# A change to a kernel

A Trainium2 kernel in raw Bass. Each change is traced through the code before it is run; then its result is given, and at the end why.

## The inputs

From the reference program:

~~~python
kernel_name = 'mk_prb_d1_jaxref_r8_4a0a99'
_drawn_inputs = setup_inputs
def setup_inputs(seed: int=0):
    np.random.seed(seed)
    _w = jnp.asarray
    def _L0_attn_setup():
        import jax, jax.numpy as jnp
        import numpy as np
        import math
        B, T, D = (4, 512, 128)
        H, DK, DV, C = (8, 128, 128, 64)
        def _rms_norm(x, eps=1e-06):
            return x * jax.lax.rsqrt(jnp.mean(x * x, axis=-1, keepdims=True) + eps)
        key = jax.random.key(seed)
        ks = jax.random.split(key, 7)
        s = 0.02
        return {'x': jax.random.normal(ks[0], (B, T, D), jnp.float32), 'Wq': jax.random.normal(ks[1], (H * DK, D), jnp.float32) * s, 'Wk': jax.random.normal(ks[2], (H * DK, D), jnp.float32) * s, 'Wv': jax.random.normal(ks[3], (H * DV, D), jnp.float32) * s, 'Wg': jax.random.normal(ks[4], (H, D), jnp.float32) * s, 'bg': jnp.full((H,), 3.0, jnp.float32), 'Wo': jax.random.normal(ks[5], (D, H * DV), jnp.float32) * s, 'qk_gain': jnp.asarray(4.0, jnp.float32)}
    _L0_attn_in = _L0_attn_setup()
    def _L0_ffn_setup():
        import jax, jax.numpy as jnp
        import numpy as np
        N, T, D = (4, 512, 128)
        NUM_EXPERTS = 8
        EXPERT_CAP = 2.0
        MLP_RATIO = 4
        HIDDEN = MLP_RATIO * D
        key = jax.random.key(seed)
        k1, k2, k3, k4 = jax.random.split(key, 4)
        x = jax.random.normal(k1, (N, T, D), dtype=jnp.float32)
        gate_w = jax.random.truncated_normal(k2, -2.0, 2.0, (D, NUM_EXPERTS), dtype=jnp.float32) * 0.02
        w1 = jax.random.normal(k3, (NUM_EXPERTS, D, HIDDEN), dtype=jnp.float32) * 0.02
        w2 = jax.random.normal(k4, (NUM_EXPERTS, HIDDEN, D), dtype=jnp.float32) * 0.02
        return {'x': x, 'gate_w': gate_w, 'w1': w1, 'w2': w2}
    _L0_ffn_in = _L0_ffn_setup()
    _d = {'L0_attn_x': _L0_attn_in['x'], 'L0_attn_Wq': _L0_attn_in['Wq'], 'L0_attn_Wk': _L0_attn_in['Wk'], 'L0_attn_Wv': _L0_attn_in['Wv'], 'L0_attn_Wg': _L0_attn_in['Wg'], 'L0_attn_bg': _L0_attn_in['bg'], 'L0_attn_Wo': _L0_attn_in['Wo'], 'L0_attn_qk_gain': _L0_attn_in['qk_gain'], 'L0_ffn_gate_w': _L0_ffn_in['gate_w'], 'L0_ffn_w1': _L0_ffn_in['w1'], 'L0_ffn_w2': _L0_ffn_in['w2']}
    _x0 = _d['L0_attn_x']
    _d['L0_attn_x'] = jax.random.normal(jax.random.fold_in(jax.random.key(seed), 1), (8, 256, 128), dtype=_x0.dtype)
    del _x0
    return _d
def setup_inputs(seed=0):
    import zlib
    import numpy as np
    out = dict(_drawn_inputs(seed))
    spreads = {'L0_attn_bg': (3.0, 0.6)}
    factors = {'L0_attn_Wg': 35.011, 'L0_ffn_gate_w': 8.0, 'L0_ffn_w1': 8.0, 'L0_ffn_w2': 8.0}
    for name, (base, spread) in spreads.items():
        noise = np.random.default_rng([zlib.crc32(name.encode()), seed]).standard_normal(out[name].shape)
        drawn = base * np.exp(spread * noise) if base else spread * noise
        out[name] = jnp.asarray(drawn.astype(out[name].dtype))
    for name, factor in factors.items():
        out[name] = (out[name] * factor).astype(out[name].dtype)
    return out
~~~

## The kernel

This version passes the check below. Parts that the changes do not touch are left out, as marked.

~~~python
import math
import concourse.bass as bass
from concourse import mybir
from contextlib import ExitStack
def norm_attention_and_expert_choice_ffn_kernel(
    nc: bass.Bass,
    x: bass.AP,
    Wq: bass.AP,
    Wk: bass.AP,
    Wv: bass.AP,
    Wg: bass.AP,
    bg: bass.AP,
    Wo: bass.AP,
    qk_gain: bass.AP,
    gate_w: bass.AP,
    w1: bass.AP,
    w2: bass.AP,
    out: bass.AP,
):
    fp32 = mybir.dt.float32
    fp32r = mybir.dt.float32r
    fp16 = mybir.dt.float16
# ... lines 23 to 25 left out
    ALU = mybir.AluOpType
    ACT = mybir.ActivationFunctionType
    AX = mybir.AxisListType
    ds = bass.ds
    P = 128
    B, T, D = x.shape
    HT = T // P
    NT = B * HT
    H = Wg.shape[0]
    C = 64
    G = 4
    GW = G * P
    E = gate_w.shape[1]
    F = w1.shape[2]
    FT = F // P
    K = 2 * T // E
    BP = B * K // P
    TOPS = 8
    LN_EPS, RMS_EPS = 1e-5, 1e-6
    NEG = -1.0e30
    UNIT = 2.0 * P
    assert D == P and HT == 2 and T == 4 * C and H == 2 * G and 2 * K == P and B * E == 64 and E == H
    def bc(ap, *shape):
        return ap.broadcast_to(list(shape))
    ctx = ExitStack()
    with ctx:
        def sb(name, shape, dt=fp32):
            return ctx.enter_context(nc.sbuf_tensor(name, shape, dt))
        def sem(name):
            return ctx.enter_context(nc.semaphore(name))
        def sems(name, n):
            return [sem(f"{name}{i}") for i in range(n)]
        bank = [ctx.enter_context(nc.psum_tensor(f"bank{i}", [P, 512], fp32)) for i in range(8)]
# ... lines 59 to 76 left out
        xT_all = front.enter_context(nc.sbuf_tensor("xT_all", [P, B, 2, T], fp32r))
        proj_w = front.enter_context(nc.sbuf_tensor("proj_w", [P, 3, 2, H * P], fp32r))
        left = front.enter_context(nc.sbuf_tensor("left", [B * E, T], fp32))
        emask = front.enter_context(nc.sbuf_tensor("emask", [B * E, E], fp32))
        with ExitStack() as c1:
            def sb1(name, shape, dt=fp32):
                return c1.enter_context(nc.sbuf_tensor(name, shape, dt))
            def sem1(name):
                return c1.enter_context(nc.semaphore(name))
# ... lines 86 to 125 left out
            DVE_TILES = 11
# ... lines 127 to 138 left out
            steps += ["q0", "q1", "k0", "k1", "xTh0", "xTl0", "xTh1", "xTl1", "xTh2", "xTl2", "xTh3", "xTl3"]
            steps += ["z", "zn", "za", "gmax", "gsh", "logg", "gsum", "ginv", "probs", "n0", "n1", "decay", "left"]
            for n, name in enumerate(steps):
                dve_at[name] = n + 1
            @block.sync
            def _(sp):
                x_v = x.rearrange("b (h p) d -> p (b h) d", p=P)
                for m in range(4):
                    sp.dma_start(x_in[:, 4 * m:4 * m + 4, :], x_v[:, 4 * m:4 * m + 4, :]).then_inc(load_x[m], 16)
                sp.dma_start(wq_in[:, :, :], Wq.rearrange("(h p) d -> p h d", p=P)).then_inc(load_q, 16)
                sp.dma_start(wk_in[:, :, :], Wk.rearrange("(h p) d -> p h d", p=P)).then_inc(load_k, 16)
                sp.dma_start(wo_in[:, :], Wo).then_inc(load_o, 16)
                sp.dma_start(wv_in[:, :, :], Wv.rearrange("(h p) d -> p h d", p=P)).then_inc(load_v, 16)
                for loaded in (*load_x, load_q, load_k, load_o, load_v):
                    sp.wait_ge(loaded, 16)
                sp.wait_ge(load_s, 64)
# ... lines 155 to 157 left out
                def done(ins):
                    nonlocal n
                    n += 1
                    ins.then_inc(made, 1)
                    pool.wait_ge(made, n)
# ... lines 163 to 191 left out
                def done(name, ins):
                    nonlocal n
                    n += 1
                    assert act_at[name] == n, name
                    ins.then_inc(a, 1)
# ... lines 197 to 200 left out
                def weight_hi(w, j):
                    name = f"{'qk'[w]}{j}"
                    act.wait_ge(pe_s, pe_at[name])
                    done(name, act.activation(proj_w[:, w, 0, j * GW:(j + 1) * GW], bank[2 + 2 * w + j][:, :], ACT.Copy))
# ... lines 205 to 234 left out
            def _(pe):
                n = 0
                def done(name, ins):
                    nonlocal n
                    n += 1
                    assert pe_at[name] == n, name
                    ins.then_inc(pe_s, 1)
# ... lines 242 to 282 left out
                BH = B * H
                pe.matmul(bank[5][:, 0:BH], later[:, :], by_tile[:, 0], start=True, stop=True)
                pe.matmul(bank[5][:, BH:2 * BH], later[:, :], by_tile[:, 0], start=True, stop=False)
                done("decay", pe.matmul(bank[5][:, BH:2 * BH], whole[:, :], by_tile[:, 1], start=False, stop=True))
                pe.wait_ge(d, dve_at["probs"])
                for t in range(HT):
# ... lines 289 to 292 left out
            def _(dve):
                n = 0
                def done(name, ins):
                    nonlocal n
                    n += 1
                    assert dve_at[name] == n, (name, n)
                    ins.then_inc(d, 1)
                def after(name):
                    dve.wait_ge(d, dve_at[name])
# ... lines 302 to 322 left out
                done("score_c", dve.tensor_scalar(score_c[:, :], gain_in[:, :], 1.0 / (math.sqrt(P) * UNIT * UNIT), None,
                                                  ALU.mult))
                dve.wait_ge(a, act_at["rs"])
                done("nw1", dve.tensor_tensor(nw[:, :], rs[:, :], rs[:, :], ALU.mult))
                after("nw1")
                done("nw2", dve.tensor_tensor(nw[:, :], nw[:, :], var[:, :], ALU.mult))
                after("nw2")
                done("nw3", dve.tensor_scalar(nw[:, :], nw[:, :], -0.5, 1.5, ALU.mult, ALU.add))
                after("nw3")
                done("rstd", dve.tensor_tensor(rstd[:, :], rs[:, :], nw[:, :], ALU.mult))
                after("rstd")
                done("shift", dve.scalar_tensor_tensor(out=shift[:, :], in0=mv[:, :, 0], scalar=-1.0, in1=rstd[:, :],
                                                       op0=ALU.mult, op1=ALU.mult))
                for t in range(DVE_TILES):
                    done(f"xn{t}", dve.tensor_scalar(xn[:, t, :], x_in[:, t, :], mv[:, t, 0:1], rstd[:, t:t + 1],
                                                     ALU.subtract, ALU.mult))
                for w, name in enumerate("qk"):
                    for j in range(2):
                        dve.wait_ge(a, act_at[f"{name}{j}"])
                        cols = slice(j * GW, (j + 1) * GW)
                        done(f"{name}{j}", dve.tensor_tensor(proj_w[:, w, 1, cols], bank[2 + 2 * w + j][:, :],
                                                             proj_w[:, w, 0, cols].bitcast(fp32), ALU.subtract))
                for m in range(4):
                    dve.wait_ge(a, act_at[f"xT{m}"])
                    src = xT[:, m * 512:(m + 1) * 512].rearrange("p (b t) -> p b t", b=2)
                    hi, lo = xT_all[:, 2 * m:2 * m + 2, 0, :], xT_all[:, 2 * m:2 * m + 2, 1, :]
                    done(f"xTh{m}", dve.tensor_copy(hi, src))
                    after(f"xTh{m}")
                    done(f"xTl{m}", dve.tensor_tensor(lo, src, hi.bitcast(fp32), ALU.subtract))
                dve.wait_ge(pe_s, pe_at["logits"])
                lg = bank[2][:, 0:NT * (H + E)].rearrange("p (t c) -> p t c", t=NT)
                done("z", dve.tensor_tensor(z[:, :, :], lg[:, :, 0:H], bc(bg_in[:, :].unsqueeze(1), P, NT, H), ALU.add))
                after("z")
                done("zn", dve.tensor_scalar(zn[:, :, :], z[:, :, :], -1.0, 0.0, ALU.mult, ALU.max))
                after("zn")
                done("za", dve.scalar_tensor_tensor(out=za[:, :, :], in0=zn[:, :, :], scalar=2.0, in1=z[:, :, :],
                                                    op0=ALU.mult, op1=ALU.add))
                done("gmax", dve.tensor_reduce(gmax[:, :], lg[:, :, H:H + E], AX.X, ALU.max))
                after("gmax")
                done("gsh", dve.tensor_tensor(gsh[:, :, :], lg[:, :, H:H + E], bc(gmax[:, :].unsqueeze(2), P, NT, E),
                                              ALU.subtract))
                dve.wait_ge(a, act_at["zln"])
                done("logg", dve.tensor_tensor(logg[:, :, :], za[:, :, :], zn[:, :, :], ALU.add))
                dve.wait_ge(a, act_at["gexp"])
                done("gsum", dve.reduce_sum(gsum[:, :], gsh[:, :, :], AX.X))
                after("gsum")
                done("ginv", dve.reciprocal(ginv[:, :], gsum[:, :]))
                after("ginv")
                done("probs", dve.tensor_tensor(
                    probs[:, :, :, :].rearrange("p h b e -> p b h e"),
                    gsh[:, :, :].rearrange("p (b h) e -> p b h e", h=HT),
                    bc(ginv[:, :].rearrange("p (b h) -> p b h", h=HT).unsqueeze(3), P, B, HT, E), ALU.mult))
                for j in range(2):
                    dve.wait_ge(a, act_at[f"n{j}"])
                    cols = slice(j * GW, (j + 1) * GW)
                    done(f"n{j}", dve.tensor_tensor(proj_w[:, 2, 1, cols], bank[3 + j][:, :],
                                                    proj_w[:, 2, 0, cols].bitcast(fp32), ALU.subtract))
                dve.wait_ge(a, act_at["decay3"])
                flat = decay[:, :, :, :].rearrange("p b h k -> p (b h k)")
                done("decay", dve.tensor_scalar(flat, flat, cross_c[:, 0:1], None, ALU.mult))
                dve.wait_ge(pe_s, pe_at["probsT"])
                done("left", dve.tensor_copy(left[:, :], bank[6][0:B * E, 0:T]))
                assert n == len(steps)
        NB = 4
        FIND = 6
        with ExitStack() as c2:
            def sb2(name, shape, dt=fp32):
                return c2.enter_context(nc.sbuf_tensor(name, shape, dt))
            def sem2(name):
                return c2.enter_context(nc.semaphore(name))
            def sems2(name, n):
                return [sem2(f"{name}{i}") for i in range(n)]
            xs = sb2("xs", [P, 2, T], fp32r)
            top = sb2("top", [B * E, 2, K])
            top_i = sb2("top_i", [B * E, K], u32)
            best = sb2("best", [B * E, TOPS])
            best_i = sb2("best_i", [B * E, TOPS], u32)
            left_next = sb2("left_next", [B * E, T])
            top_t = sb2("top_t", [B * E, 2, K])
            qk = [sb2(f"qk{i}", [P, NB, GW]) for i in range(2)]
            junk = sb2("junk", [P, NB, G, P])
            ssq = [sb2(f"ssq{i}", [P, NB * G]) for i in range(2)]
            ms = sb2("ms", [P, NB * G])
            eps_c = sb2("eps_c", [P, NB * G])
            three_c = sb2("three_c", [P, NB * G])
            lms = sb2("lms", [P, NB * G])
            r0 = sb2("r0", [P, NB * G])
            nt = sb2("nt", [P, NB * G])
            vS = [sb2(f"vS{i}", [P, HT, GW]) for i in range(2)]
            qT = sb2("qT", [P, 2, G, T], fp16)
            kT = sb2("kT", [P, 2, G, T], fp16)
            sc = sb2("sc", [P, G * HT, C])
            ex = sb2("ex", [P, G * HT, C])
            smax = sb2("smax", [P, G * HT])
            ssum = sb2("ssum", [P, G * HT])
            sinv = sb2("sinv", [P, G * HT])
            AT = sb2("AT", [P, G, 3, P])
            s_zero = sem2("s_zero")
            xs_loaded = sem2("xs_loaded")
            experts_s = sem2("experts_loaded")
            pj = sems2("projected", 6)
            sq = sems2("squared", NB)
            raw = sems2("raw_copied", NB)
            vcp = sems2("v_copied", 2)
            mean = sems2("mean_sq", 2)
            lnm = sems2("ln_mean", 2)
            rsq = sems2("rsqrt", 2)
            newt = sem2("newton")
            nrm = sems2("normalised", 2)
            tr = sems2("transposed", NB)
            hi_s = sems2("hi_copied", NB)
            lo_s = sems2("lo_copied", NB)
            cross_s = sems2("cross_scores", 2)
            diag_s = sem2("chunk_scores")
            masked = sem2("masked")
            maxed = sem2("maxed")
            shifted = sem2("shifted")
            exped = sem2("exped")
            summed = sem2("summed")
            inverted = sem2("inverted")
            attn_s = sem2("attn_ready")
            ta = sem2("attn_turned")
            at_s = sem2("attn_T_copied")
            crossed = sems2("cross_weights", 2)
            av = sem2("weighted_values")
            summed_out = sem2("residual_added")
            topk = sem2("topk")
            slots = sem2("slots_turned")
            PJB = [bank[0], bank[1], bank[6]]
            TRB = [bank[2], bank[3]]
            DB, XB, OB = bank[4], bank[5], bank[7]
            block = c2.enter_context(nc.Block())
            @block.sync
            def _(sp):
                src = xT_all[:, :, :, :].bitcast(fp32).rearrange("p b c t -> p b (c t)")
                dst = xs[:, :, :].bitcast(fp32).rearrange("p c t -> p (c t)")
                sp.dma_start(dst, src[:, 2, :]).then_inc(xs_loaded, 16)
                sp.dma_start(w1_in[:, :, :], w1.rearrange("e d f -> d e f")).then_inc(experts_s, 16)
                sp.dma_start(w2_in[:, :, :], w2.rearrange("e (f p) d -> p (e f) d", p=P)).then_inc(experts_s, 16)
                with sp.Fori(3, B) as b:
                    sp.wait_ge(pj[5], 2 * b)
                    sp.dma_start(dst, src[:, ds(b, 1), :].rearrange("p o t -> p (o t)")).then_inc(xs_loaded, 16)
                sp.wait_ge(xs_loaded, 16 * (B - 2))
                sp.wait_ge(experts_s, 32)
            @block.tensor
            def _(pe):
                def project(b, g, k, fresh=False):
                    u = 2 * b + g
                    if isinstance(b, int) and b < 2:
# ... lines 472 to 483 left out
                    mm.then_inc(pj[k], 1)
                def turn(b, g, k, fresh=False):
                    u = 2 * b + g
                    pe.wait_ge(nrm[k // 2], u + 1)
                    if k >= 2:
                        pe.wait_ge(lo_s[k - 2], u + 1)
                    elif not fresh:
                        pe.wait_ge(lo_s[k + 2], u)
                    for h in range(G):
                        mm = pe.transpose(TRB[k % 2][:, h * P:(h + 1) * P], qk[g][:, k, h * P:(h + 1) * P], ident[:, :])
                    mm.then_inc(tr[k], 1)
                PARTS = ((1, 0), (0, 1), (0, 0))
                def cross(b, g, n, fresh=False):
                    u = 2 * b + g
                    if n == 0:
# ... lines 499 to 511 left out
                    mm.then_inc(cross_s[n], 1)
                def chunk(b, g, fresh=False):
                    if not fresh:
                        pe.wait_ge(at_s, 2 * b + g)
                    for h in range(G):
                        for t in range(HT):
                            for c in range(2):
                                o = t * P + c * C
                                for m, (a_, b_) in enumerate(PARTS):
                                    mm = pe.matmul(DB[c * C:(c + 1) * C, (h * HT + t) * C:(h * HT + t + 1) * C],
                                                   qT[:, a_, h, o:o + C], kT[:, b_, h, o:o + C],
                                                   start=(m == 0), stop=(m == 2))
                    mm.then_inc(diag_s, 1)
                def turn_attn(b, g):
                    pe.wait_ge(attn_s, 2 * b + g + 1)
                    for h in range(G):
                        mm = pe.transpose(DB[:, h * P:(h + 1) * P], ex[:, h * HT:(h + 1) * HT, :].rearrange("p t s -> p (t s)"),
                                          ident[:, :])
                    mm.then_inc(ta, 1)
                def values(b, g, h, fresh=False):
                    u = 2 * b + g
                    if h == 0:
                        pe.wait_ge(at_s, u + 1)
                        pe.wait_ge(crossed[1], u + 1)
                        pe.wait_ge(vcp[1], u + 1)
                        if g == 0 and not fresh:
                            pe.wait_ge(summed_out, b)
                    for n, (blk, src, dst) in enumerate(((0, 0, 0), (2, 0, 1), (1, 1, 1))):
                        mm = pe.matmul(OB[:, dst * D:(dst + 1) * D], AT[:, h, blk, :],
                                       vS[g][:, src, h * P:(h + 1) * P], start=(g == 0 and h == 0 and n == 0),
                                       stop=(g == 1 and h == G - 1 and n > 0), skip_group_check=True)
                    if h == G - 1:
                        mm.then_inc(av, 1)
                def step(b, g, first=False, last=False, fresh1=False):
                    nb, ng = (b, 1) if g == 0 else (b + 1, 0)
                    pb, pg = (b, 0) if g == 1 else (b - 1, 1)
                    turn(b, g, 0, first)
                    if not last:
                        project(nb, ng, 0)
                    turn(b, g, 1, first)
                    if not last:
                        project(nb, ng, 1)
                    turn(b, g, 2)
                    if not last:
                        project(nb, ng, 2)
                    if not first:
                        turn_attn(pb, pg)
                    turn(b, g, 3)
                    if not last:
                        project(nb, ng, 3)
                        project(nb, ng, 4)
                    if not first:
                        for h in range(G):
                            values(pb, pg, h, fresh1)
                    if not last:
                        project(nb, ng, 5)
                    cross(b, g, 0, first)
                    chunk(b, g, first)
                    cross(b, g, 1)
                for k in range(6):
                    project(0, 0, k, fresh=True)
                step(0, 0, first=True)
                step(0, 1, fresh1=True)
                step(1, 0)
                with pe.Fori(1, B - 1) as j:
                    step(j, 1)
                    step(j + 1, 0)
                step(B - 1, 1, last=True)
                pe.wait_ge(topk, FIND * (K // TOPS) + 3)
                pe.transpose(bank[0][:, 0:B * E], top[:, :, :].rearrange("p a k -> p (a k)"), ident[0:B * E, 0:B * E])
                pe.transpose(bank[0][:, 64:64 + B * E], top_t[:, :, :].rearrange("p a k -> p (a k)"),
                             ident[0:B * E, 0:B * E]).then_inc(slots, 1)
                turn_attn(B - 1, 1)
                for h in range(G):
                    values(B - 1, 1, h)
            @block.scalar
            def _(act):
                def square(b, g, k, fresh=False):
                    u = 2 * b + g
                    act.wait_ge(pj[k], u + 1)
                    if not fresh:
                        act.wait_ge(sq[k], u)
                        act.wait_ge(nrm[k // 2], u - 1)
                    for h in range(G):
                        ins = act.activation(junk[:, k, h, :], PJB[k % 3][:, h * P:(h + 1) * P], ACT.Square,
                                             accum_out=ssq[g][:, k * G + h:k * G + h + 1])
                    ins.then_inc(sq[k], 1)
                def rsqrt(b, g, t):
                    u = 2 * b + g
                    cols = slice(t * 2 * G, (t + 1) * 2 * G)
                    act.wait_ge(mean[t], u + 1)
                    act.activation(lms[:, cols], ms[:, cols], ACT.Ln, scale=1.0 / P).then_inc(lnm[t], 1)
                    act.wait_ge(lnm[t], u + 1)
                    act.activation(r0[:, cols], lms[:, cols], ACT.Exp, scale=-0.5).then_inc(rsq[t], 1)
                def hi(b, g, k):
                    dst = (qT, kT)[k % 2][:, 0, :, (k // 2) * P:(k // 2 + 1) * P]
                    act.wait_ge(tr[k], 2 * b + g + 1)
                    act.activation(dst, TRB[k % 2][:, :].rearrange("p (h t) -> p h t", h=G), ACT.Copy)\
                       .then_inc(hi_s[k], 1)
                def value(b, g, t, fresh=False):
                    u = 2 * b + g
                    act.wait_ge(pj[NB + t], u + 1)
                    if not fresh:
                        act.wait_ge(av, u - 1)
                    act.activation(vS[g][:, t, :], PJB[1 + t][:, :], ACT.Copy).then_inc(vcp[t], 1)
                def exps(b, g):
                    act.wait_ge(shifted, 2 * b + g + 1)
                    act.activation(ex[:, :, :], sc[:, :, :], ACT.Exp).then_inc(exped, 1)
                def attn_T(b, g):
                    act.wait_ge(ta, 2 * b + g + 1)
                    for t in range(HT):
                        for c in range(2):
                            rows = slice(c * C, (c + 1) * C)
                            ins = act.activation(AT[rows, :, t, rows],
                                                 DB[t * C:(t + 1) * C, :].rearrange("p (h c) -> p h c", h=G)[:, :, rows],
                                                 ACT.Copy)
                    ins.then_inc(at_s, 1)
                def step(b, g, first=False, last=False, fresh=False):
                    nb, ng = (b, 1) if g == 0 else (b + 1, 0)
                    pb, pg = (b, 0) if g == 1 else (b - 1, 1)
                    hi(b, g, 0)
                    if not first:
                        exps(pb, pg)
                    if not last:
                        square(nb, ng, 0, fresh)
                    hi(b, g, 1)
                    if not last:
                        square(nb, ng, 1, fresh)
                        rsqrt(nb, ng, 0)
                    if not first:
                        attn_T(pb, pg)
                    hi(b, g, 2)
                    hi(b, g, 3)
                    if not last:
                        square(nb, ng, 2, fresh)
                        square(nb, ng, 3, fresh)
                        value(nb, ng, 0, fresh)
                        rsqrt(nb, ng, 1)
                        value(nb, ng, 1, fresh)
# ... lines 651 to 661 left out
                with act.Fori(1, B - 1) as j:
                    step(j, 1)
                    step(j + 1, 0)
                step(B - 1, 1, last=True)
                exps(B - 1, 1)
                attn_T(B - 1, 1)
# ... lines 668 to 678 left out
                    pool.tensor_tensor(ms[:, cols], ssq[g][:, cols], eps_c[:, cols], ALU.add).then_inc(mean[t], 1)
                    n0 = 8 * u + 4 * t
                    pool.wait_ge(rsq[t], u + 1)
                    pool.tensor_tensor(nt[:, cols], r0[:, cols], r0[:, cols], ALU.mult).then_inc(newt, 1)
                    pool.wait_ge(newt, n0 + 1)
                    pool.tensor_tensor(nt[:, cols], nt[:, cols], ms[:, cols], ALU.mult).then_inc(newt, 1)
                    pool.wait_ge(newt, n0 + 2)
                    pool.tensor_tensor(nt[:, cols], three_c[:, cols], nt[:, cols], ALU.subtract).then_inc(newt, 1)
                    pool.wait_ge(newt, n0 + 3)
                    pool.tensor_tensor(nt[:, cols], nt[:, cols], r0[:, cols], ALU.mult).then_inc(newt, 1)
                    pool.wait_ge(newt, n0 + 4)
                    pool.wait_ge(raw[2 * t + 1], u + 1)
                    rows = qk[g][:, 2 * t:2 * t + 2, :].rearrange("p k (h d) -> p (k h) d", h=G)
                    pool.tensor_tensor(rows, rows, bc(nt[:, cols].unsqueeze(2), P, 2 * G, P), ALU.mult)\
                        .then_inc(nrm[t], 1)
                with pool.Fori(0, B) as b:
                    for g in range(2):
                        for t in range(HT):
                            normalise(b, g, t)
            @block.vector
            def _(dve):
                def raw_copy(b, g, k):
                    dve.wait_ge(sq[k], 2 * b + g + 1)
                    dve.tensor_copy(qk[g][:, k, :], PJB[k % 3][:, :]).then_inc(raw[k], 1)
                def lo(b, g, k):
                    cols = slice((k // 2) * P, (k // 2 + 1) * P)
                    w = (qT, kT)[k % 2]
                    dve.wait_ge(hi_s[k], 2 * b + g + 1)
                    dve.tensor_tensor(w[:, 1, :, cols], TRB[k % 2][:, :].rearrange("p (h t) -> p h t", h=G),
                                      w[:, 0, :, cols], ALU.subtract).then_inc(lo_s[k], 1)
                def softmax_shift(b, g):
                    u = 2 * b + g
                    dve.wait_ge(diag_s, u + 1)
                    dve.scalar_tensor_tensor(out=sc[:, :, :], in0=DB[:, :].rearrange("p (h s) -> p h s", s=C),
                                             scalar=score_c[:, 0:1], in1=bc(causal[:, :].unsqueeze(1), P, G * HT, C),
                                             op0=ALU.mult, op1=ALU.add).then_inc(masked, 1)
                    dve.wait_ge(masked, u + 1)
                    dve.tensor_reduce(smax[:, :], sc[:, :, :], AX.X, ALU.max).then_inc(maxed, 1)
                    dve.wait_ge(maxed, u + 1)
                    dve.tensor_tensor(sc[:, :, :], sc[:, :, :], bc(smax[:, :].unsqueeze(2), P, G * HT, C),
                                      ALU.subtract).then_inc(shifted, 1)
                def softmax_norm(b, g):
                    u = 2 * b + g
                    dve.wait_ge(exped, u + 1)
                    dve.reduce_sum(ssum[:, :], ex[:, :, :], AX.X).then_inc(summed, 1)
                    dve.wait_ge(summed, u + 1)
                    dve.reciprocal(sinv[:, :], ssum[:, :]).then_inc(inverted, 1)
                    dve.wait_ge(inverted, u + 1)
                    dve.tensor_tensor(ex[:, :, :], ex[:, :, :], bc(sinv[:, :].unsqueeze(2), P, G * HT, C), ALU.mult)\
                       .then_inc(attn_s, 1)
                def cross_weights(b, g, n):
                    dve.wait_ge(cross_s[n], 2 * b + g + 1)
                    src = XB[:, :].rearrange("p (h t) -> p h t", h=2)
                    heads = slice(2 * n, 2 * n + 2)
                    ends = XB[0:C, :].rearrange("p (h k t) -> p h k t", h=2, t=C)[:, :, 0:4:3, :]
                    dve.tensor_scalar(AT[0:C, heads, 0:2, C:P], ends, cross_c[0:C, 0:1], None, ALU.mult)
                    w = decay[:, ds(b, 1), g * G + 2 * n:g * G + 2 * n + 2, :].rearrange("p o h k -> p (o h) k")
                    dve.tensor_tensor(AT[:, heads, 2, :].rearrange("p h (k t) -> p h k t", k=2),
                                      src[:, :, C:3 * C].rearrange("p h (k t) -> p h k t", k=2),
                                      bc(w.unsqueeze(3), P, 2, 2, C), ALU.mult).then_inc(crossed[n], 1)
                def residual(b):
                    dve.wait_ge(av, 2 * b + 2)
                    rows = x_in[:, ds(HT * b, HT), :].rearrange("p h d -> p (h d)")
                    dve.tensor_tensor(rows, rows, OB[:, 0:T], ALU.add).then_inc(summed_out, 1)
                def find(r):
                    n = FIND * r
                    if not isinstance(r, int) or r:
                        dve.wait_ge(topk, n)
                    dve.max(best[:, :], left[:, :]).then_inc(topk, 1)
                    dve.wait_ge(topk, n + 1)
                    dve.max_index(best_i[:, :], best[:, :], left[:, :]).then_inc(topk, 1)
                    dve.match_replace(left_next[:, :], best[:, :], left[:, :], -1.0).then_inc(topk, 1)
                    dve.tensor_copy(top[:, 0, ds(r * TOPS, TOPS)], best[:, :]).then_inc(topk, 1)
                    dve.wait_ge(topk, n + 3)
                    dve.tensor_copy(top_i[:, ds(r * TOPS, TOPS)], best_i[:, :]).then_inc(topk, 1)
                    dve.tensor_copy(left[:, :], left_next[:, :]).then_inc(topk, 1)
                def tokens_of_slots():
                    done = FIND * (K // TOPS)
                    dve.wait_ge(topk, done)
                    dve.tensor_copy(top[:, 1, :], top[:, 0, :]).then_inc(topk, 1)
                    dve.tensor_copy(top_t[:, 0, :], top_i[:, :]).then_inc(topk, 1)
                    dve.tensor_copy(top_t[:, 1, :], top_i[:, :]).then_inc(topk, 1)
                    dve.wait_ge(topk, done + 3)
                    dve.tensor_tensor(
                        tok_spread[:, :].rearrange("p (e k) -> p e k", e=E), bc(top_t[:, 0, :].unsqueeze(1), B * E, E, K),
                        bc(emask[:, :].unsqueeze(2), B * E, E, K), ALU.mult).then_inc(topk, 1)
                def slot_rows():
                    dve.wait_ge(slots, 1)
                    for dst, at in ((slot_gate, 0), (slot_tok, 64)):
                        for odd in range(2):
                            rows = slice(odd * K, (odd + 1) * K)
                            src = bank[0][rows, at:at + B * E].rearrange("p (bp o e) -> p o e bp", o=2, e=E)[:, odd]
                            dve.tensor_scalar(dst[rows, :, :], src, float(T * odd * (at > 0)), None, ALU.add)
                def step(b, g, first=False, last=False):
                    nb, ng = (b, 1) if g == 0 else (b + 1, 0)
                    pb, pg = (b, 0) if g == 1 else (b - 1, 1)
                    if not first:
                        softmax_shift(pb, pg)
                    lo(b, g, 0)
                    if not first:
                        softmax_norm(pb, pg)
                    lo(b, g, 1)
                    if not last:
                        raw_copy(nb, ng, 0)
                    if not last:
                        raw_copy(nb, ng, 1)
                    if not first:
                        cross_weights(pb, pg, 1)
                    lo(b, g, 2)
                    lo(b, g, 3)
                    if not last:
                        raw_copy(nb, ng, 2)
                        raw_copy(nb, ng, 3)
                    if g == 1:
                        find(b)
                    if g == 0 and not first:
                        residual(pb)
                    if last:
                        tokens_of_slots()
                    cross_weights(b, g, 0)
                dve.wait_ge(s_zero, 4)
                for k in range(NB):
                    raw_copy(0, 0, k)
                step(0, 0, first=True)
                step(0, 1)
                step(1, 0)
                with dve.Fori(1, B - 1) as j:
                    step(j, 1)
                    step(j + 1, 0)
                step(B - 1, 1, last=True)
                softmax_shift(B - 1, 1)
                cross_weights(B - 1, 1, 1)
                softmax_norm(B - 1, 1)
                slot_rows()
                residual(B - 1)
        front.close()
        with ExitStack() as c3:
            def sb3(name, shape, dt=fp32):
                return c3.enter_context(nc.sbuf_tensor(name, shape, dt))
            def sem3(name):
                return c3.enter_context(nc.semaphore(name))
            def sems3(name, n):
                return [sem3(f"{name}{i}") for i in range(n)]
            NSLOT = B * K
            onehot = [sb3(f"onehot{i}", [P, HT, E * K], fp16) for i in range(2)]
            picked = sb3("picked", [P, 2, E, NSLOT], fp32r)
            tok_bc = [sb3(f"tok_bc{i}", [P, E * K], fp16) for i in range(2)]
# ... lines 826 to 851 left out
            ACC = bank[0:4]
            UPB = [bank[4], bank[5]]
            YB = [bank[6], bank[7]]
# ... lines 855 to 857 left out
            def _(sp):
                for m in range(4):
                    sp.wait_ge(res_s, m + 1)
                    sp.dma_start(out_v[:, 4 * m:4 * m + 4, :], x_in[:, 4 * m:4 * m + 4, :]).then_inc(out_s, 16)
                sp.wait_ge(out_s, 64)
            @block.tensor
            def _(pe):
                def ask(j, k, first=False):
                    if not first:
                        pe.wait_ge(spread, 2 * j + k - 1)
                    pe.matmul(bank[k][:, :], pick_b[:, ds(2 * j + k, 1), :].rearrange("p o t -> p (o t)"),
                              tok_spread[:, :], start=True, stop=True).then_inc(asked, 1)
                def gather(j, k, first=False):
                    b = 2 * j + k
                    pe.wait_ge(hot, b + 1)
                    if not first:
                        pe.wait_ge(gath_l, b - 1)
                    for n, (rows, t) in enumerate(((xn_l, 0), (xn_l, 1), (xn_h, 0), (xn_h, 1))):
                        mm = pe.matmul(bank[2 + k][:, :], rows[:, ds(HT * b + t, 1), :].rearrange("p o d -> p (o d)"),
                                       onehot[k][:, t, :], start=(n == 0), stop=(n == 3))
                    mm.then_inc(gath, 1)
# ... lines 879 to 890 left out
                def ups(e, par, j):
                    pe.wait_ge(w1l_s[par], j + 1)
                    for f in range(FT):
                        if f >= 2:
                            pe.wait_ge(gelu[f - 2], e + 1)
                        elif not isinstance(e, int) or e:
                            pe.wait_ge(gelu[f + 2], e)
                        for n, (a_, b_) in enumerate(((1, 0), (0, 1), (0, 0))):
                            mm = pe.matmul(UPB[f % 2][:, :], w1_hl[par][:, a_, f * P:(f + 1) * P],
                                           picked[:, b_, ds(e, 1), :].rearrange("p o s -> p (o s)"),
                                           start=(n == 0), stop=(n == 2))
                        mm.then_inc(up[f], 1)
                def downs(e, par, j):
                    pe.wait_ge(gelu[FT - 1], e + 1)
                    if not isinstance(e, int) or e >= 2:
                        pe.wait_ge(gated, e - 1)
                    for s in range(BP):
                        for f in range(FT):
                            mm = pe.matmul(YB[par][:, s * D:(s + 1) * D], hid[par][:, f, s * P:(s + 1) * P],
                                           w2_in[:, ds(FT * e + f, 1), :].rearrange("p o d -> p (o d)"), start=(f == 0), stop=(f == FT - 1))
                    mm.then_inc(down, 1)
                def scatter(e, par, first=False):
                    pe.wait_ge(y_lo, e + 1)
                    pe.wait_ge(back_s, BP * e + BP)
                    for s in range(BP):
                        for n in (1, 0):
                            mm = pe.matmul(ACC[s][:, :], y_hl[par][:, n, s, :], back[par][:, s, :],
                                           start=(first and n == 1), stop=True, skip_group_check=True)
                    mm.then_inc(scat, 1)
# ... lines 920 to 945 left out
            def _(act):
                def copy_tokens(j, k, first=False):
                    act.wait_ge(asked, 2 * j + k + 1)
                    if not first:
                        act.wait_ge(hot, 2 * j + k - 1)
                    act.activation(tok_bc[k][:, :], bank[k][:, :], ACT.Copy).then_inc(spread, 1)
                def gathered_hi(j, k):
                    b = 2 * j + k
                    act.wait_ge(gath, b + 1)
                    act.activation(picked[:, 0, :, ds(K * b, K)], bank[2 + k][:, :].rearrange("p (e s) -> p e s", e=E),
                                   ACT.Copy).then_inc(gath_h, 1)
                for k in range(2):
# ... lines 958 to 962 left out
                for k in range(2):
                    gathered_hi(B // 2 - 1, k)
                def gelus(j, first=False):
                    for par in range(2):
                        e = 2 * j + par
                        for f in range(FT):
                            act.wait_ge(up[f], e + 1)
                            if f == 0 and not first:
                                act.wait_ge(down, e - 1)
                            act.activation(hid[par][:, f, :], UPB[f % 2][:, :], ACT.Gelu_apprx_tanh)\
                               .then_inc(gelu[f], 1)
# ... lines 974 to 980 left out
            def _(pool):
                for e in range(2):
                    pool.tensor_copy(w1_hl[e][:, 0, :], w1_in[:, e, :]).then_inc(w1h_s[e], 1)
                    pool.wait_ge(w1h_s[e], 1)
                    pool.tensor_tensor(w1_hl[e][:, 1, :], w1_in[:, e, :], w1_hl[e][:, 0, :].bitcast(fp32),
                                       ALU.subtract).then_inc(w1l_s[e], 1)
            @block.vector
            def _(dve):
                def split_w1(par, j):
                    dve.wait_ge(up[FT - 1], 2 * j + par - 1)
                    src = w1_in[:, ds(2 * j + par, 1), :].rearrange("p o f -> p (o f)")
                    dve.tensor_copy(w1_hl[par][:, 0, :], src).then_inc(w1h_s[par], 1)
                    dve.wait_ge(w1h_s[par], j + 1)
                    dve.tensor_tensor(w1_hl[par][:, 1, :], src, w1_hl[par][:, 0, :].bitcast(fp32),
                                      ALU.subtract).then_inc(w1l_s[par], 1)
                def onehots(j, k, first=False):
                    b = 2 * j + k
                    dve.wait_ge(spread, b + 1)
                    if not first:
                        dve.wait_ge(gath, b - 1)
                    for t in range(HT):
                        ins = dve.tensor_scalar(onehot[k][:, t, :], tok_bc[k][:, :], tok_col[:, t:t + 1], None,
                                                ALU.is_equal)
                    ins.then_inc(hot, 1)
                def gathered_lo(j, k):
                    b = 2 * j + k
                    dve.wait_ge(gath_h, b + 1)
                    dve.tensor_tensor(picked[:, 1, :, ds(K * b, K)],
                                      bank[2 + k][:, :].rearrange("p (e s) -> p e s", e=E),
                                      picked[:, 0, :, ds(K * b, K)].bitcast(fp32), ALU.subtract).then_inc(gath_l, 1)
                for k in range(2):
                    onehots(0, k, first=True)
# ... lines 1013 to 1016 left out
                for k in range(2):
                    gathered_lo(B // 2 - 1, k)
                def expert(e, par, j, peel=False, last=False):
                    for s in range(BP):
                        if s == 0 and not peel:
                            dve.wait_ge(scat, e - 1)
                        dve.tensor_scalar(back[par][:, s, :], tok_row[:, :],
                                          slot_tok[:, ds(e, 1), s:s + 1].rearrange("p o k -> p (o k)"), None,
                                          ALU.is_equal).then_inc(back_s, 1)
                    if not last:
                        split_w1(par, j + 1)
                    dve.wait_ge(down, e + 1)
                    dve.tensor_tensor(y[par][:, :, :], YB[par][:, :].rearrange("p (s d) -> p s d", s=BP),
                                      bc(slot_gate[:, ds(e, 1), :].rearrange("p o s -> p (o s)").unsqueeze(2), P, BP, D),
                                      ALU.mult).then_inc(gated, 1)
                    dve.wait_ge(gated, e + 1)
# ... lines 1033 to 1041 left out
                for par in range(2):
                    expert(E - 2 + par, par, E // 2 - 1, last=True)
                for m in range(4):
                    dve.wait_ge(moe_t, m + 1)
# ... lines 1046 to 1048 left out
_INS = ['L0_attn_x', 'L0_attn_Wq', 'L0_attn_Wk', 'L0_attn_Wv', 'L0_attn_Wg', 'L0_attn_bg', 'L0_attn_Wo',
        'L0_attn_qk_gain', 'L0_ffn_gate_w', 'L0_ffn_w1', 'L0_ffn_w2']
_OUTS = [((8, 256, 128), 'float32')]
def kernel(**inputs):
# ... lines 1053 to 1055 left out
    from concourse.bass_utils import run_bass_kernel_spmd as _run
    nc = _bacc.Bacc("TRN2", target_bir_lowering=False, num_devices=1)
    arrays, args = {}, []
    for name in _INS:
# ... lines 1060 to 1063 left out
        args.append(nc.dram_tensor(f"in_{name}_dram", a.shape, _mybir.dt.from_np(a.dtype), kind="ExternalInput").ap())
    for i, (shape, dtype) in enumerate(_OUTS):
        dt = _mybir.dt.from_np(_np.dtype(dtype))
        args.append(nc.dram_tensor(f"out_{i}_dram", shape, dt, kind="ExternalOutput").ap())
# ... lines 1068 to 1072 left out
~~~

## The check

Each version is built for the chip and then run in the instruction-level simulator with its race detector on. The run must end, and the outputs must be finite and agree with the reference within bounds. A version can fail by a data race, a semaphore race, a deadlock, NaN or inf, wrong values, a read of memory that it has not written, or a refusal by the build. The simulator fills memory that was never written with NaN and refuses most reads of bytes that still belong to an earlier tile.

## Change 1, to the kernel above

~~~diff
--- before.py
+++ after.py
@@ -397,6 +397,7 @@
             top_i = sb2("top_i", [B * E, K], u32)
             best = sb2("best", [B * E, TOPS])
             best_i = sb2("best_i", [B * E, TOPS], u32)
+            held = sb2("held", [B * E, 1])
             left_next = sb2("left_next", [B * E, T])
             top_t = sb2("top_t", [B * E, 2, K])
             qk = [sb2(f"qk{i}", [P, NB, GW]) for i in range(2)]
@@ -577,7 +578,7 @@
                     step(j, 1)
                     step(j + 1, 0)
                 step(B - 1, 1, last=True)
-                pe.wait_ge(topk, FIND * (K // TOPS) + 3)
+                pe.wait_ge(topk, FIND * (K // TOPS) + 2)
                 pe.transpose(bank[0][:, 0:B * E], top[:, :, :].rearrange("p a k -> p (a k)"), ident[0:B * E, 0:B * E])
                 pe.transpose(bank[0][:, 64:64 + B * E], top_t[:, :, :].rearrange("p a k -> p (a k)"),
                              ident[0:B * E, 0:B * E]).then_inc(slots, 1)
@@ -740,25 +741,30 @@
                     dve.wait_ge(av, 2 * b + 2)
                     rows = x_in[:, ds(HT * b, HT), :].rearrange("p h d -> p (h d)")
                     dve.tensor_tensor(rows, rows, OB[:, 0:T], ALU.add).then_inc(summed_out, 1)
-                def find(r):
-                    n = FIND * r
+                def keep(r):
+                    dve.tensor_copy(top[:, 0, ds(r * TOPS, TOPS)], best[:, :]).then_inc(topk, 1)
+                    dve.wait_ge(topk, FIND * r + 4)
+                    dve.tensor_copy(top_i[:, ds(r * TOPS, TOPS)], best_i[:, :]).then_inc(topk, 1)
+                def find(r, last=False):
                     if not isinstance(r, int) or r:
-                        dve.wait_ge(topk, n)
+                        dve.wait_ge(topk, FIND * r - 3)
+                        dve.tensor_copy(left[:, :], left_next[:, :]).then_inc(topk, 1)
+                        keep(r - 1)
                     dve.max(best[:, :], left[:, :]).then_inc(topk, 1)
-                    dve.wait_ge(topk, n + 1)
+                    dve.wait_ge(topk, FIND * r + 1)
+                    dve.tensor_copy(held[:, :], best[:, 0:1])
                     dve.max_index(best_i[:, :], best[:, :], left[:, :]).then_inc(topk, 1)
                     dve.match_replace(left_next[:, :], best[:, :], left[:, :], -1.0).then_inc(topk, 1)
-                    dve.tensor_copy(top[:, 0, ds(r * TOPS, TOPS)], best[:, :]).then_inc(topk, 1)
-                    dve.wait_ge(topk, n + 3)
-                    dve.tensor_copy(top_i[:, ds(r * TOPS, TOPS)], best_i[:, :]).then_inc(topk, 1)
-                    dve.tensor_copy(left[:, :], left_next[:, :]).then_inc(topk, 1)
                 def tokens_of_slots():
                     done = FIND * (K // TOPS)
-                    dve.wait_ge(topk, done)
+                    dve.wait_ge(topk, done - 3)
+                    dve.tensor_copy(top[:, 0, (K // TOPS - 1) * TOPS:], best[:, :]).then_inc(topk, 1)
+                    dve.tensor_copy(top_i[:, (K // TOPS - 1) * TOPS:], best_i[:, :]).then_inc(topk, 1)
+                    dve.wait_ge(topk, done - 1)
                     dve.tensor_copy(top[:, 1, :], top[:, 0, :]).then_inc(topk, 1)
                     dve.tensor_copy(top_t[:, 0, :], top_i[:, :]).then_inc(topk, 1)
                     dve.tensor_copy(top_t[:, 1, :], top_i[:, :]).then_inc(topk, 1)
-                    dve.wait_ge(topk, done + 3)
+                    dve.wait_ge(topk, done + 2)
                     dve.tensor_tensor(
                         tok_spread[:, :].rearrange("p (e k) -> p e k", e=E), bc(top_t[:, 0, :].unsqueeze(1), B * E, E, K),
                         bc(emask[:, :].unsqueeze(2), B * E, E, K), ALU.mult).then_inc(topk, 1)
~~~

### Trace

1. The diff, in order.
 - `held`: new SBUF tensor, [64, 1] fp32.
 - PE: the wait on `topk` before the slot transposes goes from 48+3 to 48+2.
 - `keep(r)`: new; copies `best` to `top` and `best_i` to `top_i`, with a wait between.
 - `find(r)`: the copy of `left_next` into `left` and the copies of round r-1 move to the start of round r; an unincremented copy into `held` is added.
 - `tokens_of_slots`: waits for 45, makes the two copies of the last round, then waits at `done - 1` and `done + 2`.

2. Shapes and space. E=8, B=8, T=256, K=2*256/8=64, TOPS=8, so there are K//TOPS=8 rounds and `done`=48. `held` needs 4 bytes per partition, so growth is negligible. Its copy moves one fp32 column of `best` from SBUF to SBUF on partitions 0 to 63, a legal operand pair for VectorE. `tensor_copy(top_i, best_i)` stays uint32 to uint32. This closes.

3. Calls. `step(0,1)` calls `find(0)`; the `Fori(1, B-1)` calls `find(j)` for j=1..6; the last step calls `find(7)`. That is eight rounds. The new argument `last=False` is never used. For symbolic j, `FIND * r - 3` and `ds(r * TOPS, TOPS)` with r=j-1 are affine forms, as are `av, u - 1` and `ds(K * b, K)` with b=2*j+k elsewhere. Offsets run from 0 to 40 in the loop and reach 48 in round 7.

4. Semaphore count, round 0: no initial wait; `max` brings `topk` to 1, wait 1, `max_index` 2, `match_replace` 3. Round 1: wait 6-3=3; copy to `left` 4; `keep(0)` copies `top` 5, waits 6*0+4=4, copies `top_i` 6; `max` 7; wait 7; 8, 9. Round 4: wait 21; 22, 23, wait 22, 24; `max` 25, wait 25; 26, 27. Round 7: wait 39; 40, 41, wait 40, 42; 43, wait 43; 44, 45. The ends are 6r+3 throughout, and every wait is reachable.

5. Does `max` of round 1 read `left` before the copy has landed? The Trainium skill's VectorE page warns that the drain does not make a same-engine read-after-write safe. The line `dve.wait_ge(topk, FIND * r + 4)` inside `keep(0)` is a wait for 4, which is the `left` increment, and it precedes `max`. In round r it is 6r-2, again exactly that copy. The wait looks misplaced before `top_i`, but it closes this read.

6. Is `left` overwritten while still searched? `max_index` and `match_replace` carry counts 6(r-1)+2 and 6(r-1)+3; the next round begins with a wait for 6r-3, the second of these. The same wait covers `left_next` and `best_i` as sources of the copies. The following `match_replace` writes `left_next` after wait 6r+1, later than the `left` copy that read it.

7. Could `max_index` replace `best_i` while `top_i` is being copied? The copy increments to 6r, and `dve.wait_ge(topk, FIND * r + 1)` stands before `max_index`. Closed by that line. `max_index` and `match_replace` also read `best` after this wait.

8. Could `max` replace `best` while `top[:, 0, ...]` is being copied from it? In round 1 the `top` copy makes 5, but only 4 is awaited before `max`. No explicit wait covers this write-after-read. Both instructions are on VectorE, with the `top_i` copy between them. The Trainium skill, on the PSUM page, calls the VectorE queue strict FIFO; the VectorE page says an unheld next op may start before the pipe is empty, and gives its stale example for a read following a write. Here the older instruction is the reader of eight elements. A whole further DVE instruction passes first, and `max` itself must consume 256 elements of `left` per partition before its result is known. An order reversal would need a later write to overtake two older instructions' reads in one in-order pipe. No such mechanism appears, though the treatment of this pair by the detector remains the residual risk.

9. `held`. It reads `best` after wait 6r+1, so its source is complete. It has no increment; the previous round's write of `held` is followed by incremented instructions and waits for 6r-2 and 6r+1, before the next write. `best` is next written by `max` of round r+1, after the wait for 6(r+1)-3, an increment of `match_replace`, which follows the `held` copy in the queue. Nobody reads `held`, so no value depends on it. The absent increment also leaves the arithmetic of step 4 untouched.

10. Coverage of `top` and `top_i`. `keep(0)` to `keep(6)` fill columns 0..55. `tokens_of_slots` uses `(K // TOPS - 1) * TOPS`=56, filling 56..63. With wait `done - 3`=45, `best` and `best_i` of round 7 are complete. The copies make 46 and 47; `done - 1`=47 precedes the reads of complete `top` and `top_i`. Every column is written before being read.

11. Tail. `top[:,1]` makes 48, `top_t[:,0]` 49, `top_t[:,1]` 50. `done + 2`=50 guards the `tok_spread` multiply, which makes 51. Is PE's changed wait one too early? It waits for 6*8+2=50, meaning exactly these three copies, so both transposes read complete tensors. The total has fallen by one because the former last `left` copy is gone; `left` is not needed after round 7. No other printed line in this block waits on `topk`.

12. Deadlock and the other engines. PE's wait for 50 depends only on VectorE's queue. `tokens_of_slots` runs before `cross_weights(7,1,0)`, as before, and its waits are met by older VectorE instructions. Does deferring the copies collide with `residual`, `raw_copy` or `lo`? Those touch `x_in`, `qk`, `qT`/`kT` and PSUM, none of which is used by the search. Parts of `project`, `cross` and `normalise` are left out, but the diff changes none of their operands.

13. Weighing. Counts, columns, final values and waits agree in first, middle and last rounds. The riskiest new access is `max` writing `best` behind the `top` copy, held by VectorE order with `dve.tensor_copy(top_i[:, ds(r * TOPS, TOPS)], best_i[:, :])` between them. The new `left` read is closed by `dve.wait_ge(topk, FIND * r + 4)`. The forecast is that the version passes, with a data race as the main alternative.

Verdict before the run: it passes the check (chance of passing: 80 in 100).

### Result

The version failed with a data race.

~~~text
RaceCondition: Single-core race (core 0)
WRITE(best) without proper synchronization with prior op READ(best) which is DVE instruction #155, but this WRITE is only synchronized with DVE instructions through #154.
Prior Instruction I-1954 : DVE TensorCopy out=[dt.float32@top_set:R[DVE_tmp_1961][[128, 64], [1, 8]]] in=[dt.float32@best_set:[[8, 64], [1, 8]]]  update:S[topk]++1
Current Instruction I-1971 : DVE Max out=[dt.float32@best_set:[[8, 64], [1, 8]]] in=[dt.float32@left_set:[[256, 64], [1, 256]]]  update:S[topk]++1
~~~

## Trying a fix

Step 8 named this pair but wrongly took queue order for protection. The message's prior instruction, DVE #155, is the register-addressed copy of `best` into `top` in `keep(r - 1)`; the later `Max` rewrites `best`. In round r the `left` copy brings `topk` to 6r-2 and the `top` copy to 6r-1, but `FIND * r + 4`, with r-1 passed in, waits only for 6r-2: synchronization ends at #154. The deferred `keep` with that count set the fault off. A repair can await 6r-1 before `max`. Raising the existing wait by one does this and still covers the `left` copy.

~~~diff
--- before.py
+++ after.py
@@ -744,5 +744,5 @@
                 def keep(r):
                     dve.tensor_copy(top[:, 0, ds(r * TOPS, TOPS)], best[:, :]).then_inc(topk, 1)
-                    dve.wait_ge(topk, FIND * r + 4)
+                    dve.wait_ge(topk, FIND * r + 5)
                     dve.tensor_copy(top_i[:, ds(r * TOPS, TOPS)], best_i[:, :]).then_inc(topk, 1)
                 def find(r, last=False):
~~~

In round 1 the wait becomes 5, after the `top` copy makes 5 and before `top_i` makes 6; in round 7 it is 41. Every wait stays reachable and no count changes. `best_i` remains guarded by the wait on `max` at 6r+1, and the tail still ends at 51. The unincremented `held` copy is the remaining risk, but it precedes the awaited `match_replace` in the same queue. A pass is expected. Chance of passing: 93 in 100.

The patched version passed the check.

The run confirms that the race is gone and that no other fault shows in the check; the patched version was not run on a chip. The patch cures the fault: the awaited count now includes the reader. It gives up only the freedom of the `top_i` copy, and of the instructions behind it, to start before the `top` copy has finished. The deferral and `held` remain.

## Why change 1 failed

For this check, queue order does not order a write after an older VectorE read, even with an instruction between them; the message shows that. Before the change, `dve.wait_ge(topk, n)` stood before `max` and counted all six increments of the round before.

Harm on a chip was not run. The Trainium skill's VectorE page measures stale reads after a write; this pair is a write after a read.

The trace in hindsight. Step 8 found the exact pair and the exact numbers, "The `top` copy makes 5, but only 4 is awaited before `max`", and then closed it on queue order. It took a strict FIFO and one instruction between the two for ordering, and left the detector's treatment of the pair as a residual risk. The same step admitted that an unheld op may start before the pipe is empty.

Step 5 noted that the wait "looks misplaced" but tested it only for the read of `left`. Step 13 repeats the false closing of step 8 when it calls the `max` write "held by VectorE order"; the counts and waits that it lists do agree from round to round, but none of them reaches the `top` copy before `max`.

The other counts recount correctly: each round ends at 6r+3, and the tail waits for 45, 47 and 50. Step 9's uncounted `held` read is covered by the later wait on `match_replace`.

To carry over. When copies and their waits are reordered on VectorE, compute for each overwritten buffer the count carried by its last reader, or by a later compute instruction of the same queue where the reader carries none, and check that a wait before the overwrite reaches it. For this check, neither queue order nor an instruction in between replaces that wait.
